# A change to a kernel

A Trainium2 kernel in Tile. Each change is traced through the code before it is run; then its result is given, and at the end why.

## The inputs

From the reference program:

~~~python
kernel_name = 'mk_decoder_preln_d4_seqx_r8_7ec63b'
~~~

The reference program's inputs, by name, type and shape:

~~~text
x: float32 [1, 1024, 128]
ctx_1024: float32 [1, 6404, 128]
mask_BxS2_bf1: bool [1, 6404]
mask_Bx1x1xS2_ik0: int32 [1, 1, 1, 6404]
L0_attn_W_Q: float32 [128, 128]
L0_attn_W_K: float32 [128, 128]
L0_attn_W_V: float32 [128, 128]
L0_attn_W_O: float32 [128, 128]
L0_xattn_Wq: float32 [128, 1024]
L0_xattn_bq: float32 [1024]
L0_xattn_Wk: float32 [128, 1024]
L0_xattn_bk: float32 [1024]
L0_xattn_Wv: float32 [128, 1024]
L0_xattn_bv: float32 [1024]
L0_xattn_Wo: float32 [1024, 128]
L0_xattn_bo: float32 [128]
L0_ffn_w1_w: float32 [512, 128]
L0_ffn_w1_s: float32 [512]
L0_ffn_w2_w: float32 [512, 128]
L0_ffn_w2_s: float32 [512]
L0_ffn_h1_w: float32 [512, 512]
L0_ffn_h1_s: float32 [512]
L0_ffn_h2_w: float32 [512, 512]
L0_ffn_h2_s: float32 [512]
L0_ffn_w3_w: float32 [128, 512]
L0_ffn_w3_s: float32 [128]
L1_attn_Wq: float32 [128, 1024]
L1_attn_bq: float32 [1024]
L1_attn_Wk: float32 [128, 1024]
L1_attn_bk: float32 [1024]
L1_attn_Wv: float32 [128, 1024]
L1_attn_bv: float32 [1024]
L1_attn_Wo: float32 [1024, 128]
L1_attn_bo: float32 [128]
L1_xattn_Wq: float32 [128, 128]
L1_xattn_Wkv: float32 [128, 256]
L1_ffn_W1: float32 [512, 128]
L1_ffn_b1: float32 [512]
L1_ffn_W2: float32 [128, 512]
L1_ffn_b2: float32 [128]
L2_attn_W_in: float32 [192, 128]
L2_attn_W_gate: float32 [192, 128]
L2_attn_conv_w: float32 [192, 1, 4]
L2_attn_conv_b: float32 [192]
L2_attn_W_out: float32 [128, 192]
L2_attn_rg_in_w: float32 [192, 192]
L2_attn_rg_in_b: float32 [192]
L2_attn_rg_gate_w: float32 [192, 192]
L2_attn_rg_gate_b: float32 [192]
L2_attn_forget_lambda: float32 [192]
L2_attn_mlp_gate_w: float32 [192, 128]
L2_attn_mlp_up_w: float32 [192, 128]
L2_attn_mlp_down_w: float32 [128, 192]
L2_attn_norm1_w: float32 [128]
L2_attn_norm2_w: float32 [128]
L2_xattn_Wq: float32 [128, 128]
L2_xattn_Wk: float32 [128, 128]
L2_xattn_Wv: float32 [128, 128]
L2_xattn_Wo: float32 [128, 128]
L2_ffn_sim_matrix: float32 [128, 16]
L2_ffn_gates: float32 [16]
L2_ffn_q_proj: float32 [16, 128, 128]
L2_ffn_k_proj: float32 [16, 128, 128]
L2_ffn_v_proj: float32 [16, 128, 128]
L2_ffn_o_proj: float32 [16, 128, 128]
L3_attn_W_Q: float32 [8, 16, 16]
L3_attn_W_K: float32 [8, 16, 16]
L3_attn_W_V: float32 [8, 16, 16]
L3_attn_W_G: float32 [128, 128]
L3_attn_W_O: float32 [128, 128]
L3_attn_gn_weight: float32 [128]
L3_attn_gn_bias: float32 [128]
L3_xattn_Wq: float32 [128, 128]
L3_xattn_bq: float32 [128]
L3_xattn_Wk: float32 [128, 128]
L3_xattn_bk: float32 [128]
L3_xattn_Wv: float32 [128, 128]
L3_xattn_bv: float32 [128]
L3_xattn_Wo: float32 [128, 128]
L3_xattn_bo: float32 [128]
L3_ffn_gate: float32 [128, 8]
L3_ffn_experts_w1: float32 [8, 128, 512]
L3_ffn_experts_w2: float32 [8, 512, 128]
L3_ffn_experts_w3: float32 [8, 128, 512]
~~~

## The kernel

This version passes the check below. Parts that the changes do not touch are left out, as marked.

~~~python
import math
from contextlib import ExitStack
import numpy as np
import concourse.bass as bass
import concourse.tile as tile
from concourse import mybir
from concourse.masks import make_identity, make_causal_mask
F32 = mybir.dt.float32
BF16 = mybir.dt.bfloat16
I32 = mybir.dt.int32
U8 = mybir.dt.uint8
AF = mybir.ActivationFunctionType
ALU = mybir.AluOpType
AX = mybir.AxisListType
PSUM = bass.MemoryType.PSUM
P = 128
S = 1024
NT = S // P
D = 128
NK = 6404
NKT = (NK + P - 1) // P
BANK = 512
# ... lines 23 to 42 left out
def _pack(*parts):
    out = np.zeros((P, sum(a.shape[1] for a in parts)), np.float32)
    at = 0
    for a in parts:
        out[:a.shape[0], at:at + a.shape[1]] = a
        at += a.shape[1]
    return out
def _constants():
    c = {}
    f = np.float32
    cols = np.zeros((P, 4), f)
    p = np.arange(P)
# ... lines 55 to 58 left out
    c["c_first"] = (p % 8 == 0).astype(f)[None, :]
    c["c_iota"] = np.arange(16, dtype=f)
    inv = (f(10000.0) ** (f(-2.0) * np.arange(4, dtype=f) / f(8))).astype(f)
    ang = (np.arange(S, dtype=f)[:, None] * inv).astype(f).astype(np.float64)
    cos, sin = np.repeat(np.cos(ang), 2, 1).T, np.repeat(np.sin(ang), 2, 1).T
    sin = sin * np.where(np.arange(8) % 2 == 0, -1.0, 1.0)[:, None]
    c["c_rope"] = np.tile(np.concatenate([cos, sin], 1), (4, 1)).astype(f)
    scale = (np.arange(0, 16, 2, dtype=f) + f(0.4 * 16)) / f(1.4 * 16)
    pos = np.arange(S, dtype=f)
    scl = (scale[None, :].astype(np.float64) ** (pos / f(512.0))[:, None]).astype(f)
    inv = (f(1.0) / f(10000.0) ** (np.arange(8, dtype=f) / f(8))).astype(f)
    ang = (pos[:, None] * inv[None, :]).astype(f).astype(np.float64)
    sign = np.where(np.arange(16) % 2 == 0, -1.0, 1.0)[:, None]
    t = np.zeros((32, 4, S), f)
    for i, k in ((0, scl), (2, (f(1.0) / scl).astype(f))):
        t[:16, i] = np.repeat(np.cos(ang) * k, 2, 1).T
        t[:16, i + 1] = np.repeat(np.sin(ang) * k, 2, 1).T * sign
    c["c_xpos"] = t.reshape(32, -1)
    gam = (1.0 - np.exp(np.linspace(math.log(1.0 / 32.0), math.log(1.0 / 512.0), 8))).astype(f)
    diff = np.arange(S)[None, :] - np.arange(P)[:, None]
# ... lines 79 to 86 stand in the diff
    g = _constants()
    g["x"] = a["x"].reshape(S, D)
    g["ctxT"] = a["ctx_1024"].reshape(NK, D).T
    for name, src in (("mask0", "mask_BxS2_bf1"), ("mask3", "mask_Bx1x1xS2_ik0")):
        m = np.zeros(NKT * P, a[src].dtype)
        m[:NK] = a[src].reshape(NK)
        g[name] = m.view(np.int32).reshape(NKT, -1)
    wq, wk = a["L0_attn_W_Q"].T, a["L0_attn_W_K"].T
    g["A1"] = _pack(wq, _swap(wq), wk, _swap(wk), a["L0_attn_W_V"].T, a["L0_attn_W_O"].T)
# ... lines 96 to 101 left out
    g["F1"] = _pack(a[n + "w1_w"].T, a[n + "w2_w"].T, _chunks(a[n + "w3_w"].T),
                    *(_col(a[n + k + "_s"]) for k in ("w1", "w2", "h1", "h2")))
    g["F2"] = _chunks(a[n + "h1_w"].T)
    g["F3"] = _chunks(a[n + "h2_w"].T)
# ... lines 106 to 110 left out
    g["C_bv"], g["C_bo"] = a[n + "bv"], a[n + "bo"]
    g["D1"] = _pack(a["L1_xattn_Wq"], a["L1_xattn_Wkv"])
    n = "L1_ffn_"
    g["G1"] = _pack(a[n + "W1"].T, _chunks(a[n + "W2"].T), _col(a[n + "b1"]))
    g["G_b2"] = a[n + "b2"]
    n = "L2_attn_"
    g["H1"] = _pack(
        a[n + "W_in"].T, a[n + "W_gate"].T, a[n + "mlp_gate_w"].T, a[n + "mlp_up_w"].T,
        _chunks(a[n + "W_out"].T, 96), _chunks(a[n + "mlp_down_w"].T, 96),
        _chunks(a[n + "rg_in_w"].T, 96), _chunks(a[n + "rg_gate_w"].T, 96),
        _col(a[n + "norm1_w"]), _col(a[n + "norm2_w"]), _chunks(a[n + "conv_w"].reshape(192, 4), 96),
# ... lines 122 to 155 left out
class Decoder:
    def __init__(self, ctx, tc, I):
        self.tc, self.nc, self.I = tc, tc.nc, I
# ... lines 159 to 161 left out
        self.sm = ctx.enter_context(tc.tile_pool(name="sm", bufs=2))
# ... lines 163 to 166 left out
        self.ident = b.tile([P, P], F32, name="ident")
        make_identity(nc, self.ident)
        self.ones = b.tile([P, P], F32, name="ones")
# ... lines 170 to 177 left out
        self.xT = b.tile([P, S], F32, name="xT")
        self.some = b.tile([P, 2], F32, name="some")
        self.w3 = b.tile([P, 770], F32, name="w3")
        self.held = ExitStack()
        self.flip = 0
    def weights(self, *parts):
        w = self.wp.tile([P, WCOLS], F32, tag="w", name="w_" + parts[0])
        at = 0
# ... lines 186 to 196 left out
    def matmul(self, *a, **k):
        return self.tc.keep_in_program_order(self.nc.tensor.matmul(*a, **k))
    def copy(self, out, in_):
        self.flip ^= 1
        if self.flip:
            self.nc.vector.tensor_copy(out, in_)
        else:
            self.nc.scalar.copy(out, in_)
    def m(self, ps):
        return ps.tile([P, BANK], F32, tag="m", name="m")
    def transposed(self, ps, dst, src, scale=None):
# ... lines 208 to 217 left out
    def normalised(self, out, src):
        nc = self.nc
        st = self.sm.tile([P, NT, 6], F32, tag="st", name="st")
        mv = self.sm.tile([P, NT, 2], F32, tag="mv", name="mv")
# ... lines 222 to 241 left out
    def add_bias(self, b):
        self.nc.vector.tensor_tensor(self.x, self.x, b[:, None, :].to_broadcast([P, NT, D]), ALU.add)
    def add_product(self, ps, pairs):
        nc = self.nc
        for h in range(2):
# ... lines 247 to 252 left out
            xs = self.x[:, 4 * h:4 * h + 4, :].rearrange("p t d -> p (t d)")
# ... lines 254 to 261 left out
    def small_core(self, ps, pool, qT, kT, v, nk, oT, weigh):
        nc = self.nc
        vw = v.shape[3]
        for h in range(2):
            acc = ps.tile([P, BANK], F32, tag="acc", name="acc")
            nc.vector.memset(acc, 0.0)
            kts = range(4 * (h + 1))
            late = []
            def values(t, off, w, ps_):
                for j in range(4):
                    nc.tensor.matmul(acc[32 * j:32 * j + vw, off:off + w], lhsT=v[:, t, j, :], rhs=ps_[j // 2][:, j % 2, :w],
                                     start=t == kts[0], stop=t == kts[-1], tile_position=(0, 32 * j))
            for t in kts:
                q0 = max(t * P, h * BANK)
                w = (h + 1) * BANK - q0
                ss = [ps.tile([P, 2, BANK], F32, tag="s", name="s") for _ in range(2)]
# ... lines 278 to 291 left out
    def small_out(self, ps, pool, o, w):
        oT = pool.tile([P, S], F32, tag="ofT", name="ofT", bufs=1)
        self.transposed(ps, oT, o)
        self.add_product(ps, [(oT, w)])
    def small_values(self, ps, v, srcT, w, nk, hd, bias=None):
        nc = self.nc
        nkt = (nk + P - 1) // P
        per = BANK // (4 * hd)
        for t0 in range(0, nkt, per):
            m = self.m(ps)
            ts = range(t0, min(t0 + per, nkt))
# ... lines 303 to 318 left out
    def rotated(self, ps, pool, out, w, ws, cos, sin, scale=None):
# ... lines 320 to 322 left out
        for o, wt, tab in ((a, w, cos), (b, ws, sin)):
# ... lines 324 to 333 left out
        w = pool.tile([P, n, S], F32, tag="tab", name="w_tab", bufs=1)
# ... lines 335 to 337 left out
    def wide_attention(self, ps, pool, qT, kT, v, nk, take, fill=iter(())):
# ... lines 339 to 345 left out
        def maxima(h, neg):
            mx = pool.tile([P, 4, nch], F32, tag="mx", name="mx")
            for c in range(nch):
                a, b = c * BANK, min((c + 1) * BANK, nk)
                for t in range(4):
                    q0 = h * BANK + t * P
                    m = self.m(ps)
                    nc.tensor.matmul(m[:, :b - a], lhsT=qT[:, q0:q0 + P], rhs=kT[:, a:b], start=True, stop=True)
                    nc.vector.tensor_reduce(mx[:, t, c:c + 1], m[:, :b - a], AX.X, ALU.max)
                    yield
            r = pool.tile([P, 4], F32, tag="r", name="r")
            part = pool.tile([P, 4], BF16, tag="part", name="part")
            nc.vector.tensor_reduce(r, mx, AX.X, ALU.max, negate=True)
            for i in range(3):
                nc.vector.tensor_copy(part, r)
                nc.vector.tensor_copy(mpad[:, :, i], part)
                if i < 2:
                    nc.vector.tensor_tensor(r, r, part, ALU.subtract)
            m = self.m(ps)
            for t in range(4):
                nc.tensor.transpose(m[:, t * P:(t + 1) * P], mpad[:, t, :], self.ident)
            nc.vector.tensor_copy(neg, m)
        negs = [pool.tile([P, BANK], BF16, tag="neg", name="neg") for _ in range(2)]
# ... lines 369 to 371 left out
        for h in range(2):
            hs = slice(h * BANK, (h + 1) * BANK)
            beside = maxima(1, negs[1]) if h == 0 else iter(())
            acc = ps.tile([P, BANK], F32, tag="acc", name="acc")
            tot = pool.tile([P, BANK], F32, tag="tot", name="tot")
            late = []
            def values(t, n, p):
                nc.tensor.matmul(acc, lhsT=v[:n, t, :], rhs=p[:n, :], start=t == 0, stop=t == nkt - 1)
# ... lines 380 to 396 left out
            oT = pool.tile([P, BANK], F32, tag="oT", name="oT")
# ... lines 398 to 403 left out
            rd = pool.tile([P, 4], F32, tag="rd", name="rd")
# ... lines 405 to 407 left out
    def l0_attn(self):
        nc, tc = self.nc, self.tc
        w = self.weights("A1")
        wv, wo = w[:, 512:640], w[:, 640:768]
        kd = self.dram.tile([P, 8, S], BF16, name="kd0")
        qd = self.dram.tile([P, 8, S], BF16, name="qd0")
        with tc.tile_pool(name="a", bufs=2) as pool:
# ... lines 415 to 426 left out
            with tc.tile_pool(name="a0", bufs=2) as pool0, tc.tile_pool(name="a0_ps", bufs=2, space=PSUM) as ps0:
# ... lines 428 to 434 left out
                cos, sin = self.tables(pool0, "c_rope")
# ... lines 436 to 452 left out
            with tc.tile_pool(name="a1", bufs=2) as pool1, tc.tile_pool(name="a1_ps", bufs=2, space=PSUM) as ps0:
                ps = _Psum(ps0, m2=2, s=3, acc=1)
                def maxima(n):
                    if n < 8:
                        return self.pairs_max(ps, pool1, qPs[n % 4], kPs[n % 4], n // 4, mpad, S, causal)
                    return ()
# ... lines 459 to 461 left out
                for n in range(8):
                    g, h = n % 4, n // 4
                    oT = pool1.tile([P, BANK], F32, tag="oT", name="oT")
                    self.pairs_core(ps, pool1, qPs[g], kPs[g], v, g, h, oT, AF.Exp, 64, maxima(n + 1), causal=causal)
                    self.pairs_norm(ps, pool1, oT, o, g, h)
            with tc.tile_pool(name="a2", bufs=2) as pool2, tc.tile_pool(name="a2_ps", bufs=2, space=PSUM) as ps0:
                self.small_out(_Psum(ps0, m=8), pool2, o, wo)
    def key_mask(self, ps, pool, name, dt):
        nc = self.nc
        raw = pool.tile([NKT, self.I[name].shape[1]], I32, tag="raw", name="raw", bufs=1)
        nc.sync.dma_start(out=raw, in_=self.I[name])
# ... lines 473 to 475 left out
        nc.tensor.transpose(m[:, :NKT], rows, self.ident[:NKT, :NKT])
# ... lines 477 to 480 left out
    def mask_row(self, out, rows, t0=0, n=NK):
        nc, full = self.nc, n // P
        if full:
            nc.sync.dma_start(out=out[:, :full * P].rearrange("o (t p) -> o t p", p=P), in_=rows[t0:t0 + full, :])
        if n % P:
            nc.sync.dma_start(out=out[:, full * P:n], in_=rows[t0 + full:t0 + full + 1, :n % P])
    def l0_xattn(self):
        nc, tc = self.nc, self.tc
        w1, w2, w3 = self.weights("B1"), self.weights("B2", "B_bv", "B_bo"), self.weights("B3")
        wq, wk, bq, bk = w1[:, :1024], w1[:, 1024:2048], w1[:, 2048:2056], w1[:, 2056:2064]
        wv, bv, bo = w2[:, :1024], w2[:, 1024:2048], w2[:, 2048:2176]
        chunks = (NK + BANK - 1) // BANK
        with tc.tile_pool(name="b", bufs=2) as pool, tc.tile_pool(name="b_ps", bufs=2, space=PSUM) as ps0:
            ps = _Psum(ps0, m=3, s=2, acc=1)
            rows, keep = self.key_mask(ps, pool, "mask0", U8)
            drop = pool.tile([P, NKT], F32, tag="drop", name="drop", bufs=1)
            nc.vector.tensor_scalar(drop, keep, 0.0, NEG, ALU.is_equal, ALU.mult)
# ... lines 498 to 504 stand in the diff
                nc.vector.tensor_copy(bars[:, a:b], m[:, :b - a])
            three = pool.tile([P, P], BF16, tag="three", name="three", bufs=1)
            nc.gpsimd.memset(three, 0.0)
            for h in range(2):
                nc.gpsimd.memset(three[64 * h:64 * h + 3, :], 1.0)
# ... lines 510 to 512 left out
            self.add_bias(bo)
            def keys_of(p):
                hs_ = slice(p * P, (p + 1) * P)
                qT = pool.tile([P, S], F32, tag="qT", name="qT")
                kT = pool.tile([P, NK], F32, tag="kT", name="kT")
                def steps():
                    for _, hs, m in self.hidden(ps, [wq[:, hs_]], [self.xT]):
                        nc.vector.tensor_scalar(qT[:, hs], m, bq[:, p:p + 1], 0.125, ALU.add, ALU.mult)
                    for c in range(chunks):
                        a, b = c * BANK, min((c + 1) * BANK, NK)
                        m = self.m(ps)
                        nc.tensor.matmul(m[:, :b - a], lhsT=wk[:, hs_], rhs=self.ctxT[:, a:b], start=True, stop=True)
# ... lines 525 to 531 stand in the diff
                for c in range(chunks):
                    if fill:
                        next(fill, None)
                    a, b = c * BANK, min((c + 1) * BANK, NK)
                    for t in range(4):
                        q0 = hf * BANK + t * P
                        ms = [self.m(ps), self.m(ps)]
                        for j, m in enumerate(ms):
                            r = slice(64 * j, 64 * j + 64)
                            nc.tensor.matmul(m[:, :b - a], lhsT=qT[r, q0:q0 + P], rhs=kT[r, a:b], start=True, stop=True)
                        for j, m in enumerate(ms):
                            junk = pool.tile([P, BANK], F32, tag="junk", name="junk", bufs=1)
                            nc.vector.tensor_tensor_reduce(junk[:, :b - a], m[:, :b - a], bars[:, a:b], 1.0, -3.0e38,
                                                           ALU.add, ALU.max, mx[:, t, j, c:c + 1])
                        yield
# ... lines 547 to 552 stand in the diff
                    nc.vector.tensor_copy(mp[:, :, :, i], part)
                    if i < 2:
                        nc.vector.tensor_tensor(r, r, part, ALU.subtract)
                m = self.m(ps)
                for t in range(4):
                    nc.tensor.transpose(m[:, t * P:(t + 1) * P], mpad[:, t, :], self.ident)
                nc.vector.tensor_copy(neg, m)
            def fill_values(v, p, t0):
                ts = range(t0, min(t0 + 4, NKT))
                m = self.m(ps)
                for i, t in enumerate(ts):
                    n = min(P, NK - t * P)
                    nc.tensor.matmul(m[:n, i * P:(i + 1) * P], lhsT=self.ctxT[:, t * P:t * P + n],
                                     rhs=wv[:, p * P:(p + 1) * P], start=True, stop=True)
                full = sum((t + 1) * P <= NK for t in ts)
                for lo, cnt, n in ((0, full, P), (full, len(ts) - full, NK % P)):
                    if cnt:
                        nc.vector.tensor_tensor(
# ... lines 571 to 580 stand in the diff
                        for j in range(2):
                            nc.tensor.matmul(acc[64 * j:64 * j + 64, :], lhsT=v[:n, t, 64 * j:64 * j + 64], rhs=pr[:n, j, :],
                                             start=t == 0, stop=t == NKT - 1, tile_position=(0, 64 * j))
                    late.clear()
                if hf == 0:
                    fill_values(v, p, 0)
                for t0 in range(0, NKT, 2):
                    new = []
                    for t in range(t0, min(t0 + 2, NKT)):
                        n = min(P, NK - t * P)
# ... lines 591 to 605 stand in the diff
                    values()
                    for t, n, pr in ps_:
                        if t == 0:
                            nc.gpsimd.tensor_copy(tot, pr)
                        else:
                            nc.gpsimd.tensor_tensor(tot[:n], tot[:n], pr[:n], ALU.add)
                    late += ps_
                    if hf == 0 and t0 % 4 == 0 and t0 + 4 < NKT:
# ... lines 614 to 648 stand in the diff
        sc = [w1[:, 1536 + 4 * i:1540 + 4 * i] for i in range(4)]
        s3 = w1[:, 1552:1680]
        with tc.tile_pool(name="f", bufs=2) as pool, tc.tile_pool(name="f_ps", bufs=2, space=PSUM) as ps0:
            ps = _Psum(ps0, m=8)
            self.layernorm(ps)
            h1 = pool.tile([P, 4, S], F32, tag="h", name="h1")
            for c in range(4):
                cs = slice(c * P, (c + 1) * P)
                a, b = self.hidden(ps, [w1[:, cs]], [self.xT]), self.hidden(ps, [w1[:, 512:1024][:, cs]], [self.xT])
# ... lines 658 to 662 left out
            for k, w in ((2, w2), (3, w3)):
# ... lines 664 to 669 left out
            for h in range(2):
# ... lines 671 to 677 left out
                nc.vector.tensor_tensor(y, m.rearrange("p (t d) -> p t d", d=P),
                                        s3[:, None, :].to_broadcast([P, 4, P]), ALU.mult)
                xs = self.x[:, 4 * h:4 * h + 4, :]
                nc.vector.tensor_tensor(xs, xs, y, ALU.add)
    def l1_attn(self):
        nc, tc = self.nc, self.tc
# ... lines 684 to 776 stand in the diff
        with tc.tile_pool(name="d", bufs=2) as pool, tc.tile_pool(name="d_ps", bufs=2, space=PSUM) as ps0:
            ps = _Psum(ps0, m=4, s=3, acc=1)
            kT = pool.tile([P, NK], F32, tag="kT", name="kT", bufs=1)
            v = pool.tile([P, NKT, P], F32, tag="v", name="v", bufs=1)
            qT = pool.tile([P, S], F32, tag="qT", name="qT", bufs=1)
            for c in range(0, NK, BANK):
# ... lines 783 to 785 left out
                self.copy(kT[:, c:c + n], m[:, :n])
            self.layernorm(ps)
            for _, hs, m in self.hidden(ps, [w[:, :128]], [self.xT]):
                nc.vector.tensor_scalar(qT[:, hs], m, 1.0 / math.sqrt(128.0), None, ALU.mult)
            def fill():
                for t0 in range(0, NKT, 4):
                    m = self.m(ps)
                    ts = range(t0, min(t0 + 4, NKT))
                    for i, t in enumerate(ts):
# ... lines 795 to 797 left out
                    full = sum((t + 1) * P <= NK for t in ts)
                    for lo, cnt, n in ((0, full, P), (full, len(ts) - full, NK % P)):
                        if cnt:
                            nc.scalar.copy(v[:n, t0 + lo:t0 + lo + cnt, :],
                                           m[:n, lo * P:(lo + cnt) * P].rearrange("p (t r) -> p t r", r=P))
                    yield
            def take(t, o, rd):
                nc.vector.scalar_tensor_tensor(self.x[:, t, :], o, rd, self.x[:, t, :], ALU.mult, ALU.add)
            self.wide_attention(ps, pool, qT, kT, v, NK, take, fill())
    def l1_ffn(self):
        nc, tc = self.nc, self.tc
        w = self.weights("G1", "G_b2")
        with tc.tile_pool(name="g", bufs=2) as pool, tc.tile_pool(name="g_ps", bufs=2, space=PSUM) as ps0:
            ps = _Psum(ps0, m=8)
            wt = pool.tile([P, 2, 512], F32, tag="wt", name="wt", bufs=1)
            for i in range(2):
                src = w[:, 512 * i:512 * i + 512]
                tot = pool.tile([P, 1], F32, tag="tot", name="tot")
# ... lines 816 to 835 left out
    def l2_attn(self):
# ... lines 837 to 842 left out
        with tc.tile_pool(name="h", bufs=1) as pool, tc.tile_pool(name="h_ps", bufs=2, space=PSUM) as ps0:
# ... lines 844 to 848 left out
            def beside(n):
# ... lines 850 to 911 left out
            def onto(dst, src, wt):
                for h in range(2):
                    m = self.m(ps)
                    for i in range(4):
                        t = 4 * h + i
                        for c in range(2):
                            nc.tensor.matmul(m[:, i * P:(i + 1) * P], lhsT=src[:, c, t * P:(t + 1) * P],
                                             rhs=wt[:, c * P:(c + 1) * P], start=c == 0, stop=c == 1)
                    d = dst[:, 4 * h:4 * h + 4, :].rearrange("p t d -> p (t d)")
                    nc.vector.tensor_tensor(d, d, m, ALU.add)
# ... lines 922 to 945 left out
    def split_keys(self, ps, pool, w, kd, bk=None, mask=None):
# ... lines 947 to 961 left out
        for c in range((NK + BANK - 1) // BANK):
# ... lines 963 to 973 left out
            if mask is not None:
                row = pool.tile([1, BANK], F32, tag="row", name="row", bufs=1)
# ... lines 976 to 983 left out
    def all_values(self, ps, v, w, copy):
        nc = self.nc
        for t0 in range(0, NKT, 4):
            m = self.m(ps)
            ts = range(t0, min(t0 + 4, NKT))
            for i, t in enumerate(ts):
                n = min(P, NK - t * P)
                nc.tensor.matmul(m[:n, i * P:(i + 1) * P], lhsT=self.ctxT[:, t * P:t * P + n], rhs=w, start=True, stop=True)
            full = sum((t + 1) * P <= NK for t in ts)
            for lo, cnt, n in ((0, full, P), (full, len(ts) - full, NK % P)):
                if cnt:
                    copy(v[:n, t0 + lo:t0 + lo + cnt, :, 0:8],
                         m[:n, lo * P:(lo + cnt) * P].rearrange("p (t h r) -> p t h r", h=16, r=8))
            yield
    def pairs_read(self, tiles, src, g, n):
        step = 4 * BANK
        for a in range(0, n, step):
            b = min(a + step, n)
            for i, t in enumerate(tiles):
                at = 16 * (2 * g + i)
                self.nc.sync.dma_start(out=t[:, a:b], in_=src[at:at + 16, :, a:b].rearrange("p i c -> (p i) c"))
    def pairs_max(self, ps, pool, qP, kP, h, mpad, nk=NK, causal=None):
# ... lines 1006 to 1041 left out
    def pairs_core(self, ps, pool, qP, kP, v, g, h, oT, func, rows, beside=None, between=None, causal=None):
        nc = self.nc
        acc = ps.tile([P, BANK], F32, tag="acc", name="acc")
# ... lines 1045 to 1047 left out
        beside = iter(beside or ())
        late = []
        nk = NK if causal is None else (h + 1) * BANK
        nkt = (nk + P - 1) // P
        def values(t, n, off, ws):
            for j in range(4):
                matmul(acc[32 * j:32 * j + v.shape[3], off:], lhsT=v[:n, t, 4 * g + j, :], rhs=ws[j][:n, :BANK - off],
                       start=t == 0, stop=t == nkt - 1, tile_position=(0, 32 * j))
# ... lines 1056 to 1101 left out
        mv = m.rearrange("p (t j r) -> p t j r", t=4, r=32)
        rd = pool.tile([P, 4, 4], F32, tag="rd", name="rd")
# ... lines 1104 to 1106 left out
    def l2_xattn(self):
# ... lines 1108 to 1115 left out
        with tc.tile_pool(name="e", bufs=2) as pool, tc.tile_pool(name="e_ps", bufs=2, space=PSUM) as ps0:
# ... lines 1117 to 1151 left out
                    oT = pool.tile([P, BANK], F32, tag="oT", name="oT")
# ... lines 1153 to 1177 left out
                nxt = pool.tile([P, NT, e], F32, tag="nxt", name="nxt", bufs=1)
# ... lines 1179 to 1187 left out
    def l2_ffn(self):
        nc, tc = self.nc, self.tc
        wq, wk, wv = self.weights("M_q", "M_sim", "M_gates"), self.weights("M_k"), self.weights("M_v")
# ... lines 1191 to 1193 left out
        with tc.tile_pool(name="m", bufs=2) as pool:
            wgt = pool.tile([P, NT, E], F32, tag="wgt", name="wgt", bufs=1)
            qT = pool.tile([P, S], F32, tag="qT", name="qT", bufs=1)
            kT = pool.tile([P, S], F32, tag="kT", name="kT", bufs=1)
# ... lines 1198 to 1226 left out
            with tc.tile_pool(name="m_ps", bufs=2, space=PSUM) as ps0:
# ... lines 1228 to 1277 left out
            with tc.tile_pool(name="m_ps2", bufs=2, space=PSUM) as ps0:
# ... lines 1279 to 1282 left out
            with tc.tile_pool(name="m_ps3", bufs=2, space=PSUM) as ps0:
# ... lines 1284 to 1288 left out
    def l3_attn(self):
# ... lines 1290 to 1294 left out
        wv, wg, wo = w[:, 1024:1152], w[:, 1152:1280], w[:, 1280:1408]
        gw, gb = w[:, 1408:1536], w[:, 1536:1664]
        with tc.tile_pool(name="r", bufs=2) as pool, tc.tile_pool(name="r_ps", bufs=2, space=PSUM) as ps0:
# ... lines 1298 to 1308 left out
                qT = pool.tile([P, S], F32, tag="qT", name="qT")
                kT = pool.tile([P, S], F32, tag="kT", name="kT")
# ... lines 1311 to 1315 left out
                oT = pool.tile([P, S], F32, tag="oT", name="oT", bufs=1)
# ... lines 1317 to 1329 left out
            st = pool.tile([P, 64], F32, tag="st", name="st", bufs=1)
# ... lines 1331 to 1349 left out
    def l3_xattn(self):
# ... lines 1351 to 1353 left out
        bv, bo = w[:, 514:642], w[:, 642:770]
        qd = self.dram.tile([P, 8, S], BF16, name="qd3")
        with tc.tile_pool(name="x", bufs=2) as pool:
# ... lines 1357 to 1363 left out
            with tc.tile_pool(name="x0", bufs=2) as pool0, tc.tile_pool(name="x0_ps", bufs=2, space=PSUM) as ps0:
# ... lines 1365 to 1384 left out
            with tc.tile_pool(name="x1", bufs=2) as pool1, tc.tile_pool(name="x1_ps", bufs=2, space=PSUM) as ps0:
                ps = _Psum(ps0, m2=2, s=3, acc=1)
                def maxima(n):
                    if n < 8:
                        return self.pairs_max(ps, pool1, qPs[n // 2], kPs[n // 2 % 2], n % 2, mpad)
                    return ()
                for n in range(8):
                    g, h = n // 2, n % 2
                    oT = pool1.tile([P, BANK], F32, tag="oT", name="oT")
# ... lines 1394 to 1397 left out
            with tc.tile_pool(name="x2", bufs=2) as pool2, tc.tile_pool(name="x2_ps", bufs=2, space=PSUM) as ps0:
# ... lines 1399 to 1401 left out
    def l3_ffn(self):
# ... lines 1403 to 1405 left out
        with tc.tile_pool(name="y", bufs=2) as pool, tc.tile_pool(name="y_ps", bufs=2, space=PSUM) as ps0:
# ... lines 1407 to 1446 left out
class _Psum:
    def __init__(self, pool, **bufs):
        self.pool, self.bufs = pool, bufs
    def tile(self, shape, dtype, tag, name):
        return self.pool.tile(shape, dtype, tag=tag, name=name, bufs=self.bufs[tag])
LAYERS = ["l0_attn", "l0_xattn", "l0_ffn", "l1_attn", "l1_xattn", "l1_ffn",
          "l2_attn", "l2_xattn", "l2_ffn", "l3_attn", "l3_xattn", "l3_ffn"]
def build(tc, I, out, layers=LAYERS):
# ... lines 1455 to 1472 left out
    I = {k: nc.dram_tensor("in_" + k, v.shape, mybir.dt.from_np(v.dtype), kind="ExternalInput").ap()
         for k, v in arrays.items()}
# ... lines 1475 to 1479 left out
~~~

## The check

Each version is built for the chip and then run in the instruction-level simulator with its race detector on. The run must end, and the outputs must be finite and agree with the reference within bounds. A version can fail by a data race, a semaphore race, a deadlock, NaN or inf, wrong values, a read of memory that it has not written, or a refusal by the build. The simulator fills memory that was never written with NaN and refuses most reads of bytes that still belong to an earlier tile. Tile gives a tile its slot at its first write; tiles of one tag take their slots in the order in which the code first writes them, while other ready work may be reordered; a deadlock over slots is found when the kernel is built.

## Change 1, to the kernel above

~~~diff
--- before.py
+++ after.py
@@ -79,8 +79,9 @@
     dec = gam.astype(np.float64)[None, :, None] ** np.maximum(diff, 0)[:, None, :]
     c["c_decay"] = np.where(diff[:, None, :] >= 0, dec, 0.0).astype(f).reshape(P, -1)
     th = (f(math.pi / (2.0 * S)) * np.arange(S, dtype=f)).astype(np.float64)
-    dist = np.where(diff >= 0, np.cos(math.pi / (2.0 * S) * diff), 0.0)
-    c["c_cosw"] = np.concatenate([dist, np.tile(np.cos(th), (P, 1)), np.tile(np.sin(th), (P, 1))], 1).astype(f)
+    dist = np.where(diff >= 0, np.cos(math.pi / (2.0 * S) * diff), 0.0)[:, :P]
+    c["c_cosw"] = np.concatenate([dist, np.tile(np.cos(th), (P, 1)), np.tile(np.sin(th), (P, 1)),
+                                  np.cos(th).reshape(NT, P).T, np.sin(th).reshape(NT, P).T], 1).astype(f)
     return c
 def _layout(inp):
     a = {k: np.asarray(v) for k, v in inp.items()}
@@ -498,7 +499,7 @@
             bars = pool.tile([P, NK], BF16, tag="bars", name="bars", bufs=1)
             for c in range(chunks):
                 a, b = c * BANK, min((c + 1) * BANK, NK)
-                row = pool.tile([1, BANK], F32, tag="oT", name="row")
+                row = pool.tile([1, BANK], F32, tag="oT", name="row", bufs=1)
                 self.mask_row(row[:, :b - a], rows, 4 * c, b - a)
                 m = self.m(ps)
                 nc.tensor.matmul(m[:, :b - a], lhsT=self.ones[0:1, :], rhs=row[:, :b - a], start=True, stop=True)
@@ -525,7 +526,7 @@
                         nc.scalar.activation(kT[:, a:b], m[:, :b - a], AF.Identity, bias=bk[:, p:p + 1])
                         yield
                 return qT, kT, steps()
-            def maxima(qT, kT, fill, hf, neg):
+            def maxima(qT, kT, fill, hf, neg, every):
                 mx = pool.tile([P, 4, 2, 13], F32, tag="mx", name="mx")
                 if fill:
                     next(fill)
@@ -547,6 +548,13 @@
                 r = pool.tile([P, 4, 2], F32, tag="r", name="r", bufs=1)
                 part = pool.tile([P, 4, 2], BF16, tag="part", name="part", bufs=1)
                 nc.vector.tensor_reduce(r, mx, AX.X, ALU.max, negate=True)
+                for j in range(2):
+                    m = self.m(ps)
+                    for t in range(4):
+                        d = pool.tile([P, P], F32, tag="diag", name="diag")
+                        nc.vector.tensor_scalar(d, self.ident, r[:, t, j:j + 1], None, ALU.mult)
+                        nc.tensor.matmul(m[:, t * P:(t + 1) * P], lhsT=self.ones, rhs=d, start=True, stop=True)
+                    nc.scalar.copy(every[:, j, :], m)
                 mp = mpad.rearrange("p t (j r) -> p t j r", r=64)
                 for i in range(3):
                     nc.vector.tensor_copy(part, r)
@@ -571,10 +579,10 @@
                             v[:n, t0 + lo:t0 + lo + cnt, :],
                             m[:n, lo * P:(lo + cnt) * P].rearrange("p (t r) -> p t r", r=P),
                             bv[:n, None, p * P:(p + 1) * P].to_broadcast([n, cnt, P]), ALU.add)
-            def core(p, hf, qT, kT, neg, v, beside):
+            def core(p, hf, qT, kT, neg, every, v, beside, before):
                 hs = slice(hf * BANK, (hf + 1) * BANK)
                 acc = ps.tile([P, BANK], F32, tag="acc", name="acc")
-                tot = pool.tile([P, 2, BANK], F32, tag="tot", name="tot", bufs=1)
+                tot = pool.tile([P, 2, BANK], F32, tag="tot", name="tot")
                 late = []
                 def values():
                     for t, n, pr in late:
@@ -591,15 +599,18 @@
                         s = ps.tile([P, 2, BANK], F32, tag="s", name="s")
                         for j in range(2):
                             r = slice(64 * j, 64 * j + 64)
-                            nc.tensor.matmul(s[:n, j, :], lhsT=kT[r, t * P:t * P + n], rhs=qT[r, hs], start=True, stop=False)
+                            nc.tensor.matmul(s[:n, j, :], lhsT=kT[r, t * P:t * P + n], rhs=qT[r, hs], start=True, stop=t > t0)
                         new.append((t, n, s))
-                    for t, n, s in new:
+                    for t, n, s in new[:1]:
                         for j in range(2):
                             r = slice(64 * j, 64 * j + 64)
                             nc.tensor.matmul(s[:n, j, :], lhsT=three[r, :n], rhs=neg[r, :], start=False, stop=True)
                     ps_ = []
                     for t, n, s in new:
-                        pr = pool.tile([P, 2, BANK], F32, tag="p", name="p", bufs=5)
+                        pr = pool.tile([P, 2, BANK], F32, tag="p", name="p", bufs=4)
+                        if t > t0:
+                            nc.vector.tensor_tensor(pr[:n], s[:n], every[:n], ALU.add)
+                            s = pr
                         nc.scalar.activation(pr[:n], s[:n], AF.Exp, bias=drop[:n, t:t + 1], scale=keep[:n, t:t + 1])
                         ps_.append((t, n, pr))
                     next(beside, None)
@@ -614,35 +625,49 @@
                         fill_values(v, p, t0 + 4)
                     if t0 + 2 < NKT:
                         next(beside, None)
+                    if t0 == 2 and before:
+                        before()
                 values()
-                m = self.m(ps)
-                for j in range(2):
-                    nc.tensor.matmul(m[64 * j:64 * j + 64, :], lhsT=self.ones[:, :64], rhs=tot[:, j, :], start=True,
-                                     stop=True, tile_position=(0, 64 * j))
-                oT = pool.tile([P, BANK], F32, tag="oT", name="oT")
-                nc.vector.reciprocal(oT, m)
-                nc.vector.tensor_tensor(oT, oT, acc, ALU.mult)
-                m = self.m(ps)
-                for i in range(4):
-                    nc.tensor.matmul(m[:, i * P:(i + 1) * P], lhsT=oT[:, i * P:(i + 1) * P],
-                                     rhs=w3[:, p * P:(p + 1) * P], start=True, stop=True)
-                xs = self.x[:, 4 * hf:4 * hf + 4, :].rearrange("p t d -> p (t d)")
-                nc.vector.tensor_tensor(xs, xs, m, ALU.add)
+                oT = pool.tile([P, BANK], F32, tag="oT", name="oT", bufs=1)
+                nc.vector.tensor_copy(oT, acc)
+                def end():
+                    m = self.m(ps)
+                    for j in range(2):
+                        for t in range(4):
+                            nc.tensor.matmul(m[:, 4 * j + t:4 * j + t + 1], lhsT=tot[:, j, t * P:(t + 1) * P],
+                                             rhs=self.ones[:, 0:1], start=True, stop=True)
+                    rd = pool.tile([P, 8], F32, tag="rd", name="rd")
+                    nc.vector.reciprocal(rd, m[:, 0:8])
+                    ms = [self.m(ps), self.m(ps)]
+                    for t in range(4):
+                        for j in range(2):
+                            r = slice(64 * j, 64 * j + 64)
+                            nc.tensor.matmul(ms[j][:, t * P:(t + 1) * P], lhsT=oT[r, t * P:(t + 1) * P],
+                                             rhs=w3[r, p * P:(p + 1) * P], start=True, stop=True)
+                    for t in range(4):
+                        for j in range(2):
+                            x = self.x[:, 4 * hf + t, :]
+                            nc.vector.scalar_tensor_tensor(x, ms[j][:, t * P:(t + 1) * P], rd[:, 4 * j + t:4 * j + t + 1], x,
+                                                           ALU.mult, ALU.add)
                 _run(beside)
+                return end
             def next_max(n, now):
                 if n == 16:
                     return None, iter(())
                 neg = pool.tile([P, BANK], BF16, tag="neg", name="neg")
+                every = pool.tile([P, 2, BANK], F32, tag="every", name="every")
                 qT, kT, fill = now[:2] + (None,) if n % 2 else keys_of(n // 2)
-                return (qT, kT, neg), maxima(qT, kT, fill, n % 2, neg)
+                return (qT, kT, neg, every), maxima(qT, kT, fill, n % 2, neg, every)
             cur, steps = next_max(0, None)
             _run(steps)
+            end = None
             for n in range(16):
                 if n % 2 == 0:
                     v = pool.tile([P, NKT, P], F32, tag="v", name="v", bufs=1)
                 nxt, steps = next_max(n + 1, cur)
-                core(n // 2, n % 2, *cur, v, steps)
+                end = core(n // 2, n % 2, *cur, v, steps, end)
                 cur = nxt
+            end()
     def l0_ffn(self):
         nc, tc = self.nc, self.tc
         w1, w2, w3 = self.weights("F1", "F_s3"), self.weights("F2"), self.weights("F3")
@@ -684,93 +709,132 @@
         w1, w2, w3 = self.weights("C1"), self.weights("C2", "C_bv", "C_bo"), self.weights("C3")
         wq, wk, bq, bk = w1[:, :1024], w1[:, 1024:2048], w1[:, 2048:2056], w1[:, 2056:2064]
         wv, bv, bo = w2[:, :1024], w2[:, 1024:2048], w2[:, 2048:2176]
+        VW = 65
         with tc.tile_pool(name="c", bufs=2) as pool, tc.tile_pool(name="c_ps", bufs=2, space=PSUM) as ps0:
-            ps = _Psum(ps0, m=2, s=2, acc=1)
-            tab = pool.tile([P, 3, S], F32, tag="tab", name="tab", bufs=1)
-            nc.sync.dma_start(out=tab, in_=self.I["c_cosw"].rearrange("p (k s) -> p k s", k=3))
-            near, cos, sin = tab[:, 0, :], tab[:, 1, :], tab[:, 2, :]
-            same = pool.tile([P, 2], F32, tag="same", name="same", bufs=1)
-            nc.gpsimd.memset(same, 0.0)
-            for j in range(2):
-                nc.gpsimd.memset(same[64 * j:64 * j + 64, j:j + 1], 1.0)
+            ps = _Psum(ps0, m=6, acc=1)
+            tab = pool.tile([P, P + 2 * S + 2 * NT], F32, tag="tab", name="tab", bufs=1)
+            nc.sync.dma_start(out=tab, in_=self.I["c_cosw"])
+            near = tab[:, :P]
+            turn = [tab[:, P + i * S:P + (i + 1) * S] for i in range(2)]
+            turn_tok = [tab[:, P + 2 * S + i * NT:P + 2 * S + (i + 1) * NT] for i in range(2)]
             self.layernorm(ps)
             self.add_bias(bo)
-            v = pool.tile([P, NT, 1024], F32, tag="v", name="v", bufs=1)
-            for t in range(NT):
+            v = pool.tile([P, NT, 16, VW], F32, tag="v", name="v", bufs=1)
+            nc.gpsimd.memset(v[:, :, :, 64:65], 1.0)
+            def all_values():
                 for hf in range(2):
                     hs = slice(hf * BANK, (hf + 1) * BANK)
-                    m = self.m(ps)
-                    nc.tensor.matmul(m, lhsT=self.xT[:, t * P:(t + 1) * P], rhs=wv[:, hs], start=True, stop=True)
-                    nc.vector.tensor_tensor(v[:, t, hs], m, bv[:, hs], ALU.add)
-            def prepared(p):
+                    for t in range(NT):
+                        m = self.m(ps)
+                        nc.tensor.matmul(m, lhsT=self.xT[:, t * P:(t + 1) * P], rhs=wv[:, hs], start=True, stop=True)
+                        nc.vector.tensor_tensor(v[:, t, 8 * hf:8 * hf + 8, :64], m.rearrange("p (h d) -> p h d", d=64),
+                                                bv[:, hs].rearrange("p (h d) -> p h d", d=64), ALU.add)
+            def projected(p):
                 cs = slice(p * P, (p + 1) * P)
                 qT = pool.tile([P, S], F32, tag="qT", name="qT")
                 kT = pool.tile([P, S], F32, tag="kT", name="kT")
                 for o, w, b in ((kT, wk, bk), (qT, wq, bq)):
                     for _, hs, m in self.hidden(ps, [w[:, cs]], [self.xT]):
                         nc.scalar.activation(o[:, hs], m, AF.Relu, bias=b[:, p:p + 1])
-                z = []
-                for i, tb in enumerate((cos, sin)):
-                    a = pool.tile([P, S], F32, tag="za", name="za")
-                    b = pool.tile([P, S], F32, tag="zb", name="zb")
-                    nc.gpsimd.tensor_tensor(a, kT, tb, ALU.mult)
-                    nc.vector.tensor_tensor_scan(b, self.ones[:, 0:1].to_broadcast([P, S]), a, 0.0, ALU.mult, ALU.add)
-                    nc.gpsimd.tensor_tensor(b, b, tb, ALU.mult)
-                    z.append(b)
-                den = pool.tile([P, S], F32, tag="den", name="den")
-                nc.gpsimd.tensor_tensor(den, z[0], z[1], ALU.add)
-                nc.gpsimd.tensor_tensor(den, den, qT, ALU.mult)
-                return qT, kT, den
-            def core(p, qT, kT, den):
-                acc = ps.tile([P, S], F32, tag="acc", name="acc")
-                late = []
-                def values(t, lo, hi, pr):
-                    for j in range(2):
-                        nc.tensor.matmul(acc[64 * j:64 * j + 64, lo:hi], lhsT=v[:, t, p * P + 64 * j:p * P + 64 * j + 64],
-                                         rhs=pr[:, j, :hi - lo], start=t == 0, stop=t == 4 * (lo // BANK) + 3,
-                                         tile_position=(0, 64 * j))
-                for t in range(NT):
-                    for hf in range(t // 4, 2):
-                        lo, hi = max(t * P, hf * BANK), (hf + 1) * BANK
-                        w, at = hi - lo, lo - t * P
-                        s = ps.tile([P, 2, BANK], F32, tag="s", name="s")
+                k = pool.tile([P, NT, P], F32, tag="k", name="k")
+                for hf in range(2):
+                    m = self.m(ps)
+                    for i in range(4):
+                        t = 4 * hf + i
+                        nc.tensor.transpose(m[:, i * P:(i + 1) * P], kT[:, t * P:(t + 1) * P], self.ident)
+                    nc.scalar.copy(k[:, 4 * hf:4 * hf + 4, :].rearrange("p t d -> p (t d)"), m)
+                qs = []
+                for i, tb in enumerate(turn):
+                    a = pool.tile([P, S], F32, tag="q%d" % i, name="qt")
+                    nc.gpsimd.tensor_tensor(a, qT, tb, ALU.mult)
+                    qs.append(a)
+                return qT, kT, k, qs
+            def summed(p, k):
+                vt = pool.tile([P, NT, 2, 2, VW], F32, tag="vt", name="vt")
+                for i, tb in enumerate(turn_tok):
+                    nc.gpsimd.tensor_tensor(vt[:, :7, :, i, :], v[:, :7, 2 * p:2 * p + 2, :],
+                                            tb[:, :7, None, None].to_broadcast([P, 7, 2, VW]), ALU.mult)
+                st = pool.tile([P, 7, 2 * VW], F32, tag="st", name="st")
+                for t0 in range(0, 7, 3):
+                    m = self.m(ps)
+                    ts = range(t0, min(t0 + 3, 7))
+                    for t in ts:
+                        for j in range(2):
+                            nc.tensor.matmul(m[64 * j:64 * j + 64, (t - t0) * 2 * VW:(t - t0 + 1) * 2 * VW],
+                                             lhsT=k[:, t, 64 * j:64 * j + 64],
+                                             rhs=vt[:, t, j, :, :].rearrange("p c d -> p (c d)"),
+                                             start=True, stop=True, tile_position=(0, 64 * j))
+                    for t in ts:
+                        mt = m[:, (t - t0) * 2 * VW:(t - t0 + 1) * 2 * VW]
+                        if t == 0:
+                            nc.vector.tensor_copy(st[:, 0, :], mt)
+                        else:
+                            nc.vector.tensor_tensor(st[:, t, :], mt, st[:, t - 1, :], ALU.add)
+                return st
+            acc = ps.tile([P, S], F32, tag="acc", name="acc")
+            def core(p, qT, kT, qs, st):
+                o = pool.tile([P, NT, 2, 64], F32, tag="o", name="o")
+                prs = []
+                for t0 in range(0, NT, 2):
+                    s = self.m(ps)
+                    for i in range(2):
+                        ts = slice((t0 + i) * P, (t0 + i + 1) * P)
                         for j in range(2):
                             r = slice(64 * j, 64 * j + 64)
-                            nc.tensor.matmul(s[:, j, :w], lhsT=kT[r, t * P:(t + 1) * P], rhs=qT[r, lo:hi], start=True, stop=True)
-                        pr = pool.tile([P, 2, BANK], F32, tag="p", name="p", bufs=3)
-                        nc.vector.tensor_tensor(pr[:, :, :w], s[:, :, :w], near[:, None, at:at + w].to_broadcast([P, 2, w]),
-                                                ALU.mult)
-                        late.append((t, lo, hi, pr))
-                        if len(late) > 1:
-                            values(*late.pop(0))
-                values(*late.pop(0))
-                m = self.m(ps)
-                for t in range(NT):
-                    nc.tensor.matmul(m[:, 2 * t:2 * t + 2], lhsT=den[:, t * P:(t + 1) * P], rhs=same, start=True, stop=True)
-                rd = pool.tile([P, 2 * NT], F32, tag="rd", name="rd")
-                nc.vector.tensor_scalar(rd, m[:, :2 * NT], 1e-6, None, ALU.max)
-                nc.vector.reciprocal(rd, rd)
+                            at = (2 * i + j) * P
+                            nc.tensor.matmul(s[:, at:at + P], lhsT=kT[r, ts], rhs=qT[r, ts], start=True, stop=True)
+                    pr = pool.tile([P, 4, P], F32, tag="p", name="p", bufs=5)
+                    nc.vector.tensor_tensor(pr, s.rearrange("p (n q) -> p n q", q=P), near[:, None, :].to_broadcast([P, 4, P]),
+                                            ALU.mult)
+                    prs += [(pr, 0), (pr, 2)]
+                rd = pool.tile([P, NT, 2], F32, tag="rd", name="rd")
+                for t0 in range(0, NT, 3):
+                    ts = range(t0, min(t0 + 3, NT))
+                    m = self.m(ps)
+                    n = len(ts)
+                    for t in ts:
+                        pr, n0 = prs[t]
+                        at = [((t - t0) * 2 + j) * VW for j in range(2)]
+                        for j in range(2):
+                            nc.tensor.matmul(m[:, at[j]:at[j] + VW], lhsT=pr[:, n0 + j, :], rhs=v[:, t, 2 * p + j, :],
+                                             start=True, stop=t == 0)
+                        if t:
+                            for i in range(2):
+                                for j in range(2):
+                                    r = slice(64 * j, 64 * j + 64)
+                                    nc.tensor.matmul(m[:, at[j]:at[j] + VW], lhsT=qs[i][r, t * P:(t + 1) * P],
+                                                     rhs=st[r, t - 1, i * VW:(i + 1) * VW], start=False, stop=i == 1)
+                    mv = m[:, :2 * n * VW].rearrange("p (t j d) -> p t j d", j=2, d=VW)
+                    rt = rd[:, t0:t0 + n, :]
+                    nc.vector.tensor_scalar(rt, mv[:, :, :, 64], 1e-6, None, ALU.max)
+                    nc.vector.reciprocal(rt, rt)
+                    nc.vector.tensor_tensor(o[:, t0:t0 + n], mv[:, :, :, :64], rt[:, :, :, None].to_broadcast([P, n, 2, 64]), ALU.mult)
+                return o
+            def onto(p, o):
                 oT = pool.tile([P, S], F32, tag="oT", name="oT")
                 for hf in range(2):
-                    hs = slice(hf * BANK, (hf + 1) * BANK)
-                    nc.scalar.copy(oT[:, hs], acc[:, hs])
-                for t in range(0, NT, 2):
-                    ms = [self.m(ps), self.m(ps)]
-                    for i in range(2):
-                        for j in range(2):
-                            r = slice(64 * j, 64 * j + 64)
-                            nc.tensor.matmul(ms[j][:, i * P:(i + 1) * P], lhsT=oT[r, (t + i) * P:(t + i + 1) * P],
-                                             rhs=w3[r, p * P:(p + 1) * P], start=True, stop=True)
-                    for i in range(2):
-                        for j in range(2):
-                            x = self.x[:, t + i, :]
-                            nc.vector.scalar_tensor_tensor(x, ms[j][:, i * P:(i + 1) * P], rd[:, 2 * (t + i) + j:2 * (t + i) + j + 1],
-                                                           x, ALU.mult, ALU.add)
-            cur = prepared(0)
+                    m = self.m(ps)
+                    for i in range(4):
+                        nc.tensor.transpose(m[:, i * P:(i + 1) * P], o[:, 4 * hf + i].rearrange("p j d -> p (j d)"), self.ident)
+                    nc.scalar.copy(oT[:, hf * BANK:(hf + 1) * BANK], m)
+                for t in range(NT):
+                    nc.tensor.matmul(acc[:, t * P:(t + 1) * P], lhsT=oT[:, t * P:(t + 1) * P], rhs=w3[:, p * P:(p + 1) * P],
+                                     start=p == 0, stop=p == 7)
+            cur = projected(0)
+            all_values()
+            sums = summed(0, cur[2])
+            o = None
             for p in range(8):
-                nxt = prepared(p + 1) if p < 7 else None
-                core(p, *cur)
-                cur = nxt
+                nxt = projected(p + 1) if p < 7 else None
+                if o is not None:
+                    onto(p - 1, o)
+                nsums = summed(p + 1, nxt[2]) if p < 7 else None
+                o = core(p, cur[0], cur[1], cur[3], sums)
+                cur, sums = nxt, nsums
+            onto(7, o)
+            for hf in range(2):
+                xs = self.x[:, 4 * hf:4 * hf + 4, :].rearrange("p t d -> p (t d)")
+                nc.vector.tensor_tensor(xs, xs, acc[:, hf * BANK:(hf + 1) * BANK], ALU.add)
     def l1_xattn(self):
         nc, tc = self.nc, self.tc
         w = self.weights("D1")
~~~

### Trace

1. The hunks, in order.
- `c_cosw`: `dist` is cut to 128 columns and two [128, 8] tables are added, 128 + 2048 + 16 = 2192 columns.
- `row` (tag `oT`) gets `bufs=1`.
- `maxima` gains `every`; new tag `diag`, 8 matmuls, 2 more `m` tiles and 2 ScalarE copies.
- l0 `core`: `tot` goes to 2 slots and `p` from 5 to 4; odd key tiles get the negated maximum from VectorE instead of the `three` matmul.
- l0 tail: `oT` has 1 slot; the normalisation moves into `end()`, called in the next core at `t0 == 2`; new tags `every` and `rd`.
- `l1_attn` is rewritten: PSUM `m=6, acc=1`; `v` is [P, 8, 16, 65]; new `k`, `q0`, `q1`, `vt`, `st`, `o`; one `acc` [P, 1024] serves all 8 head pairs.

2. Table. `tab` is P + 2S + 2·NT = 2192 columns, equal to the constant. `near` is 0:128, `turn` is 128:1152 and 1152:2176, `turn_tok` is 2176:2184 and 2184:2192. `cos(th).reshape(8,128).T[p,t]` is the value for token 128t + p, which matches the layout of `v`.

3. `every`. `d` is diag(r[:, t, j]), and `ones.T @ d` puts r of query q in column q of every partition. Four `start=True, stop=True` matmuls with K = 128 fill the 512 columns and nothing accumulates. These lines stand before the loop that subtracts `part` from `r`, so the full value is read. `every[:, j, :]` is written for both j. `every` for n+1 is written during core n, so two are live against 2 slots.

4. l0 score loop. NKT = 51. t0 = 0: tile 0 has `stop=False` and is closed by `three`; tile 1 has `stop=True` and adds `every`. t0 = 50: only tile 50 (n = 4), on the `three` path. The row tiles j = 0, 1 write `s[:n, j, :]` of a [P, 2, 512] fp32 tile, one bank each. Live `p` tiles are two in `late` and two new, and `values()` follows, so 4 slots suffice.

5. Deferred `end`. Does `oT` with one slot lock up? Core n writes `oT` at its tail. `end` n reads it at t0 = 2 of core n+1, earlier in the code than the write of the next `oT`. `tot` n is read at the same point, while `tot` n+1 uses the second slot. `end` takes three `m` tiles against `m=3`, and `maxima` yields only after the readers of its `ms` are emitted. `rd` reads columns 0:8, all written. The row tiles `oT[r]` write `ms[j]`, separate tiles and so separate banks. The last `end()` follows the loop. No cycle appears.

6. Space. l0 PSUM stays 3 + 4 + 1 = 8 banks. l0 SBUF changes by +4 (`tot`) −4 (`p`) +8 (`every`) +1 (`diag`) −2 (`oT`) KiB, about +7 KiB. `WCOLS` and the base pools are left out, so the total cannot be formed. l1 PSUM is 6 + 2 = 8 banks, which fits exactly.

7. l1 up to `summed`. `v[..., :64]` is written for heads 0–7 and 8–15, and column 64 by the memset. `vt[:, :7]` is written for i = 0, 1, and only t < 7 is read. GpSimd operands are all in SBUF. In `summed`, trips t0 = 0, 3, 6 use at most 3·130 = 390 columns. Both j have K = 128 and differ only in column tile `(0, 64 * j)`. The Trainium skill, PSUM — Partial Sum Buffer, allows different column tiles into one bank on disjoint partitions. `st[:, 0..6]` is written in a chain, with one PSUM input per instruction.

8. l1 `core`, the scores. `s = self.m(ps)` is [P, 512] fp32, a single bank. The matmul is `s[:, at:at + P], lhsT=kT[r, ts], rhs=qT[r, ts]` with `r = slice(64 * j, 64 * j + 64)`. For p = 0, t0 = 0:
- i=0, j=0: operands on partitions 0–63, columns 0:128
- i=0, j=1: operands on partitions 64–127, columns 128:256
- i=1: the same pair at 256:384 and 384:512.
All four write partitions 0–127 of the bank. Can neighbours overlap? The Trainium skill, TensorE: Matmul & The Clock Gate, takes the row tile from the operands' start partition and says K < 128 matmuls in distinct row groups run concurrently, with starts a few ns apart. Matmuls start and end in order, but that does not keep their writes apart. The PSUM page states that different row tiles may not access one bank at the same time and that software must synchronise them; two such writes into one bank × quadrant raised the collision error at 4 or more columns. Here each writes 128 columns. Tile gives two TensorE instructions queue order only. The removed code had `s` as [P, 2, BANK] with `s[:, j, :w]`, one bank per row tile, and that separation is gone. No line puts a wait between j = 0 and j = 1. This is a PSUM bank conflict on every t0 of every p.

9. l1 `core`, the second group. For t = 1: j=0 starts columns 130:195, then j=1 has `start=True` at 195:260 in the same bank and quadrants, which clears the written-bits of j=0. The `qs[0]` matmul for j=0, with `start=False`, then overwrites instead of adding, so the in-tile term of the even head is lost for t ≥ 1. These matmuls also alternate row tiles `qs[i][r]`, `st[r]` into the one bank `m`, a second conflict of the kind in step 8.

10. `onto`. `acc[:, t*P:(t+1)*P]` with `start=p == 0`: at p = 0, t = 0..3 each clear bank 0, leaving bits only on columns 384:512; bank 1 behaves alike. At p = 1, t = 0, 1, 2, 4, 5, 6 overwrite, which drops head pair 0 from those token tiles. The values are finite and wrong.

11. l1 slots. `p` has 4 live of 5. `o` has 2 slots, and `onto(p-1)` is emitted before `core(p)`. `qT`, `kT`, `q0`, `q1`, `k`, `st` each hold current and next in 2 slots. No deadlock follows from these.

12. Weighing. The l0 changes close, with only the SBUF total unformed, which leaves some room for a refusal at build. Three faults sit in `l1_attn`. The bank conflict of step 8 is met at the first `core` call, on every schedule, while the run is in progress. The lost sums of steps 9 and 10 come later in the code and would show only at the output comparison. The run is expected to stop on the unordered row-tile writes into the bank of `s`.

Verdict before the run: it fails with a data race (chance of passing: 2 in 100).

### Result

The version failed with a data race.

~~~text
PsumBankConflict: PSUM bank conflict (core 0): PE WRITE(m_19580) and the earlier PE WRITE(m_19580) both use PSUM bank 0, partitions 0-31, and nothing orders them: the earlier instruction is PE instruction #9395 and engine PE is only synchronized with PE instructions through #9380. PSUM collision: two Tensor Engine matmuls from different row tiles (stationary operands at SBUF partitions 0 and 64, tiling mode 64x128) write the same PSUM bank quadrant (partitions 0-127 and 0-127) without ordering. The PE array runs different row tiles of one tiling mode concurrently; on trn2 this is NRT error 1004 (PSUM_COLLISION) at 4 or more fp32 columns per matmul and silently wrong sums at 1-2 columns.
Prior Instruction I-19581 :  PE Matmult out=[dt.float32@m_19580_set:[[512, 128], [1, 128]]] in=[dt.float32@qT_19413_set:[[1024, 64], [1, 128]], dt.float32@kT_19414_set:[[1024, 64], [1, 128]]] start_tensor_calc=True stop_tensor_calc=True tile_size=(64, 128) tile_position=(0, 0) 
Current Instruction I-19582 :  PE Matmult out=[dt.float32@m_19580_set+128:[[512, 128], [1, 128]]] in=[dt.float32@qT_19413_set+65536:[[1024, 64], [1, 128]], dt.float32@kT_19414_set+65536:[[1024, 64], [1, 128]]] start_tensor_calc=True stop_tensor_calc=True tile_size=(64, 128) tile_position=(64, 0) 
~~~

## Trying a fix

Step 8 found it: I-19581 and I-19582 are the j = 0 and j = 1 score matmuls, row tiles 0 and 64, in `m_19580`, bank 0. The repair tried here gives each row tile of the scores a bank of its own; for steps 9 and 10 it uses full-height state matmuls and keeps the written-bits intact.

~~~diff
--- before.py
+++ after.py
@@ -722,4 +722,6 @@
             v = pool.tile([P, NT, 16, VW], F32, tag="v", name="v", bufs=1)
             nc.gpsimd.memset(v[:, :, :, 64:65], 1.0)
+            st = pool.tile([P, 7, 4 * VW], F32, tag="st", name="st", bufs=1)
+            nc.gpsimd.memset(st, 0.0)
             def all_values():
                 for hf in range(2):
@@ -755,5 +757,4 @@
                     nc.gpsimd.tensor_tensor(vt[:, :7, :, i, :], v[:, :7, 2 * p:2 * p + 2, :],
                                             tb[:, :7, None, None].to_broadcast([P, 7, 2, VW]), ALU.mult)
-                st = pool.tile([P, 7, 2 * VW], F32, tag="st", name="st")
                 for t0 in range(0, 7, 3):
                     m = self.m(ps)
@@ -766,26 +767,33 @@
                                              start=True, stop=True, tile_position=(0, 64 * j))
                     for t in ts:
-                        mt = m[:, (t - t0) * 2 * VW:(t - t0 + 1) * 2 * VW]
-                        if t == 0:
-                            nc.vector.tensor_copy(st[:, 0, :], mt)
-                        else:
-                            nc.vector.tensor_tensor(st[:, t, :], mt, st[:, t - 1, :], ALU.add)
+                        for j in range(2):
+                            r = slice(64 * j, 64 * j + 64)
+                            bs = slice(2 * j * VW, 2 * (j + 1) * VW)
+                            mt = m[r, (t - t0) * 2 * VW:(t - t0 + 1) * 2 * VW]
+                            if t == 0:
+                                nc.vector.tensor_copy(st[r, 0, bs], mt)
+                            else:
+                                nc.vector.tensor_tensor(st[r, t, bs], mt, st[r, t - 1, bs], ALU.add)
                 return st
             acc = ps.tile([P, S], F32, tag="acc", name="acc")
+            for hf in range(2):
+                nc.vector.memset(acc[:, hf * BANK:(hf + 1) * BANK], 0.0)
             def core(p, qT, kT, qs, st):
                 o = pool.tile([P, NT, 2, 64], F32, tag="o", name="o")
                 prs = []
-                for t0 in range(0, NT, 2):
-                    s = self.m(ps)
-                    for i in range(2):
+                for t0 in range(0, NT, 4):
+                    ss = [self.m(ps), self.m(ps)]
+                    for i in range(4):
                         ts = slice((t0 + i) * P, (t0 + i + 1) * P)
                         for j in range(2):
                             r = slice(64 * j, 64 * j + 64)
-                            at = (2 * i + j) * P
-                            nc.tensor.matmul(s[:, at:at + P], lhsT=kT[r, ts], rhs=qT[r, ts], start=True, stop=True)
-                    pr = pool.tile([P, 4, P], F32, tag="p", name="p", bufs=5)
-                    nc.vector.tensor_tensor(pr, s.rearrange("p (n q) -> p n q", q=P), near[:, None, :].to_broadcast([P, 4, P]),
-                                            ALU.mult)
-                    prs += [(pr, 0), (pr, 2)]
+                            nc.tensor.matmul(ss[j][:, i * P:(i + 1) * P], lhsT=kT[r, ts], rhs=qT[r, ts], start=True, stop=True)
+                    pair = []
+                    for s in ss:
+                        pr = pool.tile([P, 4, P], F32, tag="p", name="p", bufs=5)
+                        nc.vector.tensor_tensor(pr, s.rearrange("p (n q) -> p n q", q=P),
+                                                near[:, None, :].to_broadcast([P, 4, P]), ALU.mult)
+                        pair.append(pr)
+                    prs += [(pair, i) for i in range(4)]
                 rd = pool.tile([P, NT, 2], F32, tag="rd", name="rd")
                 for t0 in range(0, NT, 3):
@@ -797,12 +805,11 @@
                         at = [((t - t0) * 2 + j) * VW for j in range(2)]
                         for j in range(2):
-                            nc.tensor.matmul(m[:, at[j]:at[j] + VW], lhsT=pr[:, n0 + j, :], rhs=v[:, t, 2 * p + j, :],
-                                             start=True, stop=t == 0)
-                        if t:
-                            for i in range(2):
-                                for j in range(2):
-                                    r = slice(64 * j, 64 * j + 64)
-                                    nc.tensor.matmul(m[:, at[j]:at[j] + VW], lhsT=qs[i][r, t * P:(t + 1) * P],
-                                                     rhs=st[r, t - 1, i * VW:(i + 1) * VW], start=False, stop=i == 1)
+                            self.matmul(m[:, at[j]:at[j] + VW], lhsT=pr[j][:, n0, :], rhs=v[:, t, 2 * p + j, :],
+                                        start=True, stop=t == 0)
+                            if t:
+                                for i in range(2):
+                                    self.matmul(m[:, at[j]:at[j] + VW], lhsT=qs[i][:, t * P:(t + 1) * P],
+                                                rhs=st[:, t - 1, (2 * j + i) * VW:(2 * j + i + 1) * VW],
+                                                start=False, stop=i == 1)
                     mv = m[:, :2 * n * VW].rearrange("p (t j d) -> p t j d", j=2, d=VW)
                     rt = rd[:, t0:t0 + n, :]
@@ -819,6 +826,6 @@
                     nc.scalar.copy(oT[:, hf * BANK:(hf + 1) * BANK], m)
                 for t in range(NT):
-                    nc.tensor.matmul(acc[:, t * P:(t + 1) * P], lhsT=oT[:, t * P:(t + 1) * P], rhs=w3[:, p * P:(p + 1) * P],
-                                     start=p == 0, stop=p == 7)
+                    self.matmul(acc[:, t * P:(t + 1) * P], lhsT=oT[:, t * P:(t + 1) * P], rhs=w3[:, p * P:(p + 1) * P],
+                                start=p == 0 and t % 4 == 0, stop=p == 7)
             cur = projected(0)
             all_values()
@@ -829,6 +836,6 @@
                 if o is not None:
                     onto(p - 1, o)
+                o = core(p, cur[0], cur[1], cur[3], sums)
                 nsums = summed(p + 1, nxt[2]) if p < 7 else None
-                o = core(p, cur[0], cur[1], cur[3], sums)
                 cur, sums = nxt, nsums
             onto(7, o)
~~~

Each score bank now takes one row tile. State matmuls span 128 rows against zeroed off-head blocks, so every sum closes before the next `start=True`. Each `acc` bank clears once, in kept order. One `st` of 7280 bytes replaces two of 3640; `summed` now follows the reading `core`. Four `p` tiles fit five slots. Risks are the start rule on `acc`, the ordered calls and values in later layers; these weigh lightly. Chance of passing: 85 in 100.

The patched version stopped with an error in the simulator.

~~~text
RuntimeError: I-20834: start=False matmul into acc_19414 outside an open accumulation group in that PSUM bank (none started, already stopped, or the data belongs to another group): missing start=True?
~~~

### A second try, on top of the first

The run shows that the row-tile fault is gone: the first `core` went through, and the first patch fell short in `onto`. The message names a `start=False` matmul into `acc_19414` with no open group over its data. The first patch gave `start=True` only to columns 0:128 of each bank, at p = 0, and the memset opens no group. With `stop=p == 7`, t = 0 at p = 7 closes the bank before t = 1 to 3, and by the instruction numbers I-20834 is that t = 1 matmul. The repair tried here is one opening matmul over all 512 columns of each bank, then only additions, and one stop on its last matmul. `small_core` likewise narrows its columns inside one group. The still zero `st[:, 0, :P]` serves as stationary operand, so no space is added.

~~~diff
--- before.py
+++ after.py
@@ -778,5 +778,6 @@
             acc = ps.tile([P, S], F32, tag="acc", name="acc")
             for hf in range(2):
-                nc.vector.memset(acc[:, hf * BANK:(hf + 1) * BANK], 0.0)
+                self.matmul(acc[:, hf * BANK:(hf + 1) * BANK], lhsT=st[:, 0, :P], rhs=self.xT[:, hf * BANK:(hf + 1) * BANK],
+                            start=True, stop=False)
             def core(p, qT, kT, qs, st):
                 o = pool.tile([P, NT, 2, 64], F32, tag="o", name="o")
@@ -827,5 +828,5 @@
                 for t in range(NT):
                     self.matmul(acc[:, t * P:(t + 1) * P], lhsT=oT[:, t * P:(t + 1) * P], rhs=w3[:, p * P:(p + 1) * P],
-                                start=p == 0 and t % 4 == 0, stop=p == 7)
+                                start=False, stop=p == 7 and t % 4 == 3)
             cur = projected(0)
             all_values()
~~~

The opener writes exact zeros over a whole bank and sets every bit, so 32 later matmuls per bank add inside one open group, and only the last closes it. Tile's queue order keeps opener, additions and stop in order. Tile makes the first write of `st` by `summed` wait for the opener's read. PSUM stays at eight banks. What remains is a stricter group rule for columns last written before the stop, or wrong values in either rewritten layer. Chance of passing: 85 in 100.

The patched version passed the check.

The run confirms separate score banks, full-height state sums and one opened group per `acc` bank; no hunk ran alone, nor was the patched version run on a chip. It cures the fault. It gives up some freedom of order: one `st` puts the writes of `st` in `summed(p + 1)` behind the reads in `core(p)`, and `self.matmul` fixes more order. The second try's remark that t = 0 at p = 7 would close the bank early names what stopped the first try: by the instruction numbers, I-20834 is the t = 1 matmul of `onto(7)`. "`small_core` likewise narrows its columns inside one group" rests partly on left-out lines: the calls of `values`.

## Why change 1 failed

The rule is in the Trainium skill, PSUM — Partial Sum Buffer: two row tiles of one tiling mode must not write one bank × quadrant unsynchronised, and disjoint columns do not help. Before the change, `s` was [P, 2, BANK] written as `s[:, j, :w]`, which gave each row tile its own bank. A chip would be harmed: at 128 columns per matmul, that page reports error 1004 from 4 columns upward.

Steps 9 and 10 rest on a second rule of that page: `start=True` clears the written-bits of the whole bank in the quadrants written, so a sum still open there is overwritten by its next `start=False` matmul. The first try's single start per bank respects that rule in kept order, since a clear bit means overwrite. The simulator is stricter: it also wants a group still open in the bank, which the first try's `stop=p == 7` had closed at t = 0; one stop on the bank's last matmul keeps it open until then.

The trace in hindsight. Step 8 decided it, naming the pair of row tiles, the columns and the bank of `s` that the first message reports.

The faults of steps 9 and 10 were never run as written, since the run stopped earlier. The patched version removes both: each sum in `m` closes before the next `start=True`, with all 128 rows in every matmul, and `acc` is opened once per bank before `core`. The first try credits the closing to the 128 rows. It comes from moving the state matmuls into the `j` loop in kept order, while the 128 rows remove the row-tile conflict that step 9 also names. Step 12 expects the lost sums to "show only at the output comparison"; the second run shows that the simulator also checks accumulation groups, so they would likely have stopped the run at the matmul itself.

Step 6 left the SBUF total open because of left-out lines (`WCOLS`, the base pools). The result settles it: the build accepted the space and found no slot deadlock.

To carry over. When a change packs matmuls whose operands start at different SBUF partitions (here 0 and 64, K = 64) into column ranges of one PSUM tile, check whether two row tiles of one tiling mode now write the same bank × quadrant; disjoint columns and queue order do not protect them, a bank per row tile does. Then check each sum that stays open in a bank × quadrant: another `start=True` in that bank × quadrant before its last addition breaks it, and one opening matmul over all its columns, with no further `start=True` there and `stop=True` only on the last matmul there, keeps it whole.
